# A change to a kernel

A Trainium2 kernel in raw Bass for eight cores. Each change is traced through the code before it is run; then its result is given, and at the end why.

## The inputs

The reference program's inputs, by name, type and shape, before any split over the cores:

~~~text
x: float32 [2, 1024, 256]
cond_1024: float32 [2, 256]
L0_cond_W: float32 [512, 512]
L0_cond_W_b: float32 [512]
L0_cond_U: float32 [512, 256]
L0_cond_U_b: float32 [256]
L0_attn_Wq: float32 [1024, 128]
L0_attn_Wk: float32 [256, 128]
L0_attn_Wv: float32 [256, 128]
L0_attn_Wo: float32 [256, 1024]
L0_attn_q_phase_angle: float32 [16]
L0_attn_alibi_log_slopes: float32 [16]
L0_cond2_W1: float32 [256, 256]
L0_cond2_b1: float32 [256]
L0_cond2_W2: float32 [256, 256]
L0_cond2_b2: float32 [256]
L0_ffn_Wg: float32 [8, 256]
L0_ffn_bg: float32 [8]
L0_ffn_W1: float32 [8, 64, 256]
L0_ffn_W2: float32 [8, 256, 64]
~~~

## The kernel

This version passes the check below. Parts that the changes do not touch are left out, as marked.

~~~python
from contextlib import ExitStack
import concourse.bass as bass
import numpy as np
from concourse import mybir
F32 = mybir.dt.float32
F16 = mybir.dt.float16
U32 = mybir.dt.uint32
I32 = mybir.dt.int32
ACT = mybir.ActivationFunctionType
ALU = mybir.AluOpType
AX = mybir.AxisListType
P = 128
# ... lines 13 to 27 left out
HEADS, GROUPS, HD = 16, 4, 64
REP = HEADS // GROUPS
INNER = HEADS * HD
IC = INNER // P
NB = T // P
KEY_CHUNKS = P // STEPS
QW = P // STRIPES
HALF_T = T // 2
SCORE_SCALE = HD ** -0.5
POS_SCALE = 16.0
PEAK_SCALE = 32.0
MASKED, MASK_STEP = -60000.0, 32.0
RING = 4
LAG = 3
ROUND = 1.5 * 2.0 ** 23
TURN = (6.28125, 0.0019340515136718750, 2 * np.pi - 6.28125 - 0.0019340515136718750)
PI_BELOW = 3.1415925
EXPERTS, RANK = 8, 64
ER = EXPERTS * RANK
MT = ER // P
QB = ROWS // P
FFN_SCALE = 2.0
# ... lines 50 to 55 stand in the diff
            return ctx.enter_context(nc.sbuf_tensor(name, shape, dt))
        kept = Kept()
        kept.ident = sb("ident", [P, P])
        kept.ident16 = sb("ident16", [P, P], F16)
        kept.big_ident, kept.ident_by_key = sb("big_ident", [P, P], F16), sb("ident_by_key", [P, P], F16)
        kept.hist_hi, kept.hist_lo = (sb(name, [P, KT, NB, STEPS, KEY_CHUNKS], F16) for name in ("hist_hi", "hist_lo"))
        kept.stripe_is = sb("stripe_is", [P, STRIPES])
        kept.x_rows = sb("x_rows", [P, KT, ROWS])
        kept.wq_hi, kept.wq_lo = sb("wq_hi", [P, INNER], F16), sb("wq_lo", [P, INNER], F16)
        kept.wkv_hi, kept.wkv_lo = sb("wkv_hi", [P, 2, GROUPS * HD], F16), sb("wkv_lo", [P, 2, GROUPS * HD], F16)
        kept.woT_hi, kept.woT_lo = sb("woT_hi", [P, IC, D], F16), sb("woT_lo", [P, IC, D], F16)
        kept.w1_hi, kept.w1_lo = sb("w1_hi", [P, KT, ER], F16), sb("w1_lo", [P, KT, ER], F16)
        kept.wg_hi, kept.wg_lo = sb("wg_hi", [P, KT, EXPERTS], F16), sb("wg_lo", [P, KT, EXPERTS], F16)
        kept.w2T_hi, kept.w2T_lo = sb("w2T_hi", [P, MT, D], F16), sb("w2T_lo", [P, MT, D], F16)
        kept.bg_wide = sb("bg_wide", [P, EXPERTS])
        kept.gate = sb("gate", [P, KT])
        kept.spread = sb("spread", [64, ER], F16)
        kept.expert_no = sb("expert_no", [P, EXPERTS])
        kept.mask_q = sb("mask_q", [P, P], F16)
        kept.mask_k = sb("mask_k", [P, QW], F16)
        kept.wo_raw, kept.w1_raw, kept.w2_raw = sb("wo_raw", [P, IC, D]), sb("w1_raw", [P, KT, ER]), sb("w2_raw", [P, MT, D])
        kept.wg_raw = sb("wg_raw", [P, KT, EXPERTS])
        kept.select = sb("select", [P, STRIPES, P], F16)
        kept.q_a = sb("q_a", [P, GROUPS, NB, REP, QW], F16)
# ... lines 80 to 88 stand in the diff
    def sem(name):
        return sems.enter_context(nc.semaphore(name))
    w_hi, w_lo = sb("w_hi", [P, 2 * KT, G3], F16), sb("w_lo", [P, 2 * KT, G3], F16)
    bias = sb("bias", [P, GT])
    scaled_bias = sb("scaled_bias", [P, GT])
    h0T = sb("h0T", [P, KT])
    xp_hi, xp_lo = sb("xp_hi", [P, GT, STEPS, CHUNKS], F16), sb("xp_lo", [P, GT, STEPS, CHUNKS], F16)
    wide = [P, KT, CHUNKS]
    starts = [sb(f"start{i}", wide) for i in range(3)]
    h32 = [sb(f"h32_{i}", wide) for i in range(2)]
    rh32, rh_hi, rh_lo = sb("rh32", wide), sb("rh_hi", wide, F16), sb("rh_lo", wide, F16)
    uh32, uh_hi, uh_lo = sb("uh32", wide), sb("uh_hi", wide, F16), sb("uh_lo", wide, F16)
    t32, t_hi, t_lo = sb("t32", wide), sb("t_hi", wide, F16), sb("t_lo", wide, F16)
    r_gate = sb("r_gate", wide)
    u_gate, u_not = [sb(f"u_gate{i}", wide) for i in range(3)], [sb(f"u_not{i}", wide) for i in range(2)]
    zeros = sb("zeros", [P, CHUNKS], F16)
    path = sb("path", [P, KT, STEPS + 1, CHUNKS], F16)
    off = sb("off", wide, F16)
    off_r, off_rh, off_u, off_z, off_c = (sb(name, wide, F16) for name in ("off_r", "off_rh", "off_u", "off_z", "off_c"))
    gap, ahead_of = sb("gap", wide), sb("ahead_of", wide)
    off_sq = sb("off_sq", wide)
    decay, miss, move = sb("decay", wide), sb("miss", wide), sb("move", wide)
# ... lines 111 to 117 left out
    def early_sb(name, shape, dt=F32):
        return beginning.enter_context(nc.sbuf_tensor(name, shape, dt))
# ... lines 120 to 142 left out
    banks = [ctx.enter_context(nc.psum_tensor(f"gru_bank{i}", [P, 512], F32)) for i in range(8)]
# ... lines 144 to 146 left out
    w_in = [[sem(f"w_in{n}_{part}") for part in ("W", "U")] for n in range(2)]
    angle_in, slope_in, small_in, bias_in, h0_in, wq_in, tables_in, stripe_in, rest_in, cond_in, late_in, ident_in, keys_in = (
        sem(name) for name in ("angle_in", "slope_in", "small_in", "bias_in", "h0_in", "wq_in", "tables_in", "stripe_in", "rest_in", "cond_in", "late_in", "ident_in", "keys_in"))
# ... lines 150 to 192 left out
        return a.rearrange("p (h a) -> p h a", a=1).broadcast_to((a.shape[0], a.shape[1], n))
    def sums(bank, l):
        return bank[(l // QUAD) % 2][:, :].rearrange("p (m q j) -> p m q j", m=KT, q=QUAD)[:, :, l % QUAD, :]
    off_bank = [cand_bank, side_bank]
    def off_at(n):
        return off_bank[n % 2][:, :].rearrange("p (s k j) -> p s k j", s=4, k=KT)[:, n // 2 % 4, :, :]
    def quad(a, n):
        return a[:, :, QUAD * n:QUAD * (n + 1), :]
    def four_sums(bank, n):
        return bank[n % 2][:, :].rearrange("p (k q j) -> p k q j", k=KT, q=QUAD)
    QUADS = STEPS // QUAD
    def until_settled(engine, name, one_pass):
        engine.wait_ge(verdict[name], 1)
        engine.sem_inc(verdict[name], -1)
        more = engine.value_load(unsettled[0:1, 0:1], min_val=0, max_val=P)
        with engine.If(more > 0):
            with engine.Fori(0, 2 * CHUNKS):
                again = engine.value_load(unsettled[0:1, 0:1], min_val=0, max_val=P)
                with engine.If(again > 0):
                    one_pass()
                    engine.wait_ge(verdict[name], 1)
# ... lines 214 to 223 stand in the diff
                         ins["xT"].rearrange("(k p) t -> p k t", p=P)[:, :, HALF_T * c:HALF_T * (c + 1)]).then_inc(x_in[c], 16)
        for name, at, part_in in zip(("W", "U"), W_PARTS, w_in[1]):
            sp.dma_start(w_raw[:, KT:2 * KT, at], ins[name][KT * P:2 * KT * P, :].rearrange("(k p) n -> p k n", p=P)).then_inc(part_in, 16)
        sp.dma_start(kept.ident16[:, :], ins["ident16"]).then_inc(ident_in, 16)
        sp.dma_start(kept.ident[:, :], ins["ident"]).then_inc(ident_in, 16)
        sp.dma_start(wkv_raw[:, 0, :], ins["wkT"]).then_inc(tables_in, 16)
        sp.dma_start(wkv_raw[:, 1, :], ins["wvT"]).then_inc(tables_in, 16)
        sp.dma_start(wq_raw[:, :, :, :].rearrange("p h d x -> p (h d x)"), ins["wqT"]).then_inc(wq_in, 16)
        sp.dma_start(kept.stripe_is[:, :], ins["stripe_is"].broadcast_to((P, STRIPES))).then_inc(stripe_in, 16)
        sp.dma_start(c_bias[:, :, :].rearrange("p l k -> p (l k)"), ins["c_bias"]).then_inc(small_in, 16)
        sp.dma_start(c1T[:, :, :], ins["c1T"].rearrange("(k p) n -> p k n", p=P)).then_inc(cond_in, 16)
        sp.dma_start(c2T[:, :, :], ins["c2T"].rearrange("(k p) n -> p k n", p=P)).then_inc(cond_in, 16)
        sp.dma_start(kept.wg_raw[:, :, :], ins["wgT"].rearrange("(k p) n -> p k n", p=P)).then_inc(late_in, 16)
        sp.dma_start(kept.w1_raw[:, :, :], ins["w1T"].rearrange("(k p) n -> p k n", p=P)).then_inc(late_in, 16)
        for n in range(2):
            sp.dma_start(kept.wo_raw[:, 4 * n:4 * n + 4, :], ins["woT"][512 * n:512 * (n + 1), :].rearrange("(c p) d -> p c d", p=P)).then_inc(late_in, 16)
        sp.dma_start(kept.w2_raw[:, :, :], ins["w2T"].rearrange("(m p) d -> p m d", p=P)).then_inc(late_in, 16)
        sp.dma_start(kept.bg_wide[:, :], ins["bg"].broadcast_to((P, EXPERTS))).then_inc(rest_in, 16)
        for k in range(KT):
            sp.dma_start(kept.x_rows[:, k, :], ins["xT_rows"][P * k:P * (k + 1), :]).then_inc(rest_in, 16)
        sp.dma_start(key_rows[64:P, :], ins["key_rows"]).then_inc(keys_in, 16)
        for to, name in ((ident_in_time, "big_ident"), (mask_q_in_time, "mask_q")):
            sp.dma_start(to[:, :], ins[name]).then_inc(keys_in, 16)
        for to, name in ((kept.big_ident, "big_ident"), (kept.mask_k, "mask_k"), (kept.spread, "spread")):
            sp.dma_start(to[:, :], ins[name]).then_inc(rest_in, 16)
        sp.dma_start(kept.expert_no[:, :], ins["expert_no"].broadcast_to((P, EXPERTS))).then_inc(rest_in, 16)
        sp.wait_ge(wq_in, 16)
        sp.wait_ge(tables_in, TABLES)
        sp.wait_ge(rest_in, REST)
# ... lines 253 to 260 stand in the diff
            nonlocal done
            op.then_inc(prepared, 1)
            done += 1
            pool.wait_ge(prepared, done)
        pool.wait_ge(angle_in, 16)
        step(G.tensor_scalar(whole_turns[:, :], angle[:, :], 1 / (2 * np.pi), ROUND, ALU.mult, ALU.add))
        step(G.tensor_scalar(whole_turns[:, :], whole_turns[:, :], ROUND, None, ALU.subtract))
        for part in TURN:
            step(G.tensor_scalar(cos[:, :], whole_turns[:, :], part, None, ALU.mult))
            step(G.tensor_tensor(angle[:, :], angle[:, :], cos[:, :], ALU.subtract))
        G.tensor_scalar(angle[:, :], angle[:, :], PI_BELOW, -PI_BELOW, ALU.min, ALU.max).then_inc(angles_set, 1)
        pool.wait_ge(bias_in, 16)
        G.tensor_scalar(scaled_bias[:, :], bias[:, :], WSCALE, None, ALU.mult).then_inc(bias_set, 1)
        step(G.memset(ones[:, :], 1.0))
        def x_high(c):
            pool.wait_ge(x_in[c], 16)
            at = slice(HALF_CHUNKS * c, HALF_CHUNKS * (c + 1))
            for k in range(KT):
                G.tensor_copy(xT_hi[:, k, :, at], xT[:, k, HALF_T * c:HALF_T * (c + 1)].rearrange("p (j l) -> p l j", l=STEPS)).then_inc(x_hi_set[c], 1)
        x_high(1)
        pool.wait_ge(x_hi_set[1], KT)
        pool.wait_ge(sines_set, 1)
# ... lines 283 to 293 left out
        def rotation():
            pool.wait_ge(wq_in, 16)
            for n in range(2):
# ... lines 297 to 302 left out
                pool.sem_inc(rotated, 1)
# ... lines 304 to 333 left out
        def history():
            for q in range(STEPS):
                pool.wait_ge(hist_hi_set, q + 1)
                G.tensor_tensor(kept.hist_lo[:, :, :, q, :], in_blocks(h32[q % 2][:, :, :]), kept.hist_hi[:, :, :, q, :], ALU.subtract).then_inc(hist_lo_set, 1)
            pool.sem_inc(hist_hi_set, -STEPS)
        def history_from_path():
            pool.wait_ge(path_set, 1 + STEPS)
            pool.wait_ge(off_r_set, 1)
            step(G.memset(miss_sq[:, :, :, :], 0.0))
            for q in range(STEPS):
                last = G.tensor_copy(kept.hist_hi[:, :, :, q, :], in_blocks(path[:, :, q + 1, :]))
            step(last)
        def sizes():
            pool.wait_ge(off_start_set, 2)
            step(G.tensor_scalar(off_sq[:, :, :], rest_up[:, :, 0, :], 1 / UP, None, ALU.mult))
            step(G.tensor_tensor(miss_sq[:, 1, :, :], off_sq[:, :, :], off_sq[:, :, :], ALU.mult))
            for q in range(STEPS - 1):
                pool.wait_ge(off_kept, q + 1)
                step(G.tensor_tensor(in_blocks(off_sq[:, :, :]), kept.hist_lo[:, :, :, q, :], kept.hist_lo[:, :, :, q, :], ALU.mult))
                step(G.tensor_tensor(miss_sq[:, 1, :, :], miss_sq[:, 1, :, :], off_sq[:, :, :], ALU.add))
            pool.sem_inc(off_seen, 1)
# ... lines 355 to 362 stand in the diff
        for name, at, part_in in zip(("W", "U"), W_PARTS, w_in[0]):
            act.dma_start(w_raw[:, 0:KT, at], ins[name][0:KT * P, :].rearrange("(k p) n -> p k n", p=P)).then_inc(part_in, 16)
        act.dma_start(h0T[:, :], ins["cond"]).then_inc(h0_in, 16)
        def weights_high(n, part):
            at = W_PARTS[part]
            act.wait_ge(w_in[n][part], 16)
            for k in range(KT * n, KT * (n + 1)):
                A(w_hi[:, k, at], w_raw[:, k, at], ACT.Copy, scale=WSCALE).then_inc(w_hi_set, 1)
        def x_high(c):
            act.wait_ge(x_in[c], 16)
            at = slice(HALF_CHUNKS * c, HALF_CHUNKS * (c + 1))
            for k in range(KT):
                A(xT_hi[:, k, :, at], xT[:, k, HALF_T * c:HALF_T * (c + 1)].rearrange("p (j l) -> p l j", l=STEPS), ACT.Copy).then_inc(x_hi_set[c], 1)
        act.wait_ge(angles_set, 1)
        A(sin[:, :], angle[:, :], ACT.Sin)
        A(half_sin[:, :], angle[:, :], ACT.Sin, scale=0.5).then_inc(sines_set, 1)
        act.wait_ge(slope_in, 16)
        A(slope[64:67, :], slope[64:67, :], ACT.Exp).then_inc(slope_exp_set, 1)
        act.wait_ge(bias_set, 1)
        A(table_out[:, :], scaled_bias[:, 0:1], ACT.Sigmoid)
        weights_high(0, 0)
# ... lines 384 to 391 left out
        def preparation():
            for j, (raw, hi, _) in enumerate(early):
# ... lines 394 to 454 left out
        def one_pass(first=0, beside=None, layers=None, kept_too=False, path_too=False):
# ... lines 456 to 468 left out
                    keep(q - 1)
                if path_too and q:
                    keep_path(q - 1)
                if beside is not None:
                    next(beside, None)
                if layers and q in layers:
                    layer(*layers[q])
            if kept_too:
                keep(count - 1)
            if path_too:
                keep_path(count - 1)
            act.sem_inc(r_sum, cold - count)
            for counted_up in (u_sum, c_sum_set):
                act.sem_inc(counted_up, -count)
        work = preparation()
        one_pass(STEPS - WARM, work)
        one_pass(0, work)
        one_pass(0, work, {LAYER_AT + 5: (0, c_sig), LAYER_AT + 10: (1, kept.gate)}, path_too=True)
        evaluate()
        for _ in work:
            pass
# ... lines 490 to 497 stand in the diff
            for k in range(KT * n, KT * (n + 1)):
                dve.wait_ge(w_hi_set, 2 * KT * n + KT * part + k % KT + 1)
                V.scalar_tensor_tensor(out=w_lo[:, k, at], in0=w_raw[:, k, at], scalar=WSCALE, in1=w_hi[:, k, at],
                                       op0=ALU.mult, op1=ALU.subtract).then_inc(w_split, 1)
        def x_low(c):
            for k in range(KT):
                dve.wait_ge(x_hi_set[c], k + 1)
                at = slice(HALF_CHUNKS * c, HALF_CHUNKS * (c + 1))
                V.tensor_tensor(xT_lo[:, k, :, at], xT[:, k, HALF_T * c:HALF_T * (c + 1)].rearrange("p (j l) -> p l j", l=STEPS),
                                xT_hi[:, k, :, at], ALU.subtract).then_inc(x_split, 1)
        V.memset(zeros[:, :], 0.0)
        V.memset(kept.v_hi[:, :, :, HD:2 * HD], 1.0).then_inc(warm_set, 1)
        V.memset(kept.v_lo[:, :, :, HD:2 * HD], 0.0)
        V.memset(move[:, :, 0], 0.0)
        weights_low(0, 0)
        x_low(0)
        x_low(1)
        weights_low(0, 1)
        dve.wait_ge(h0_in, 16)
        V.tensor_copy(starts[0][:, :, 0], h0T[:, :]).then_inc(start_set, 1)
        dve.wait_ge(bias_set, 1)
# ... lines 519 to 528 left out
        def warm_up():
# ... lines 530 to 554 left out
            dve.sem_inc(c_set, -WARM)
            for counted_up in (r_set, u_set, uh32_set, t32_set, h32_set):
                dve.sem_inc(counted_up, 1 - WARM)
# ... lines 558 to 619 left out
        def compare_off():
# ... lines 621 to 631 left out
            dve.sem_inc(compared, -3)
# ... lines 633 to 672 left out
        def take_off(precise):
            for counted_up in (r_set, u_set, c_set, h32_set, uh32_set, t32_set):
                dve.sem_inc(counted_up, -STEPS)
            if precise:
                dve.sem_inc(rh32_set, -STEPS)
        ends = h32[(STEPS - 1) % 2]
        moves = 0
        def correct(was, now, last):
# ... lines 681 to 694 left out
            dve.sem_inc(decay_set, 1 - STEPS)
        def compare():
# ... lines 697 to 703 left out
            dve.sem_inc(compared, -3)
        def conclude():
            dve.wait_ge(verdict["dve"], 1)
            dve.sem_inc(verdict["dve"], -1)
            V.tensor_copy(unsettled[:, :], side_bank[0:1, 0:1]).then_inc(verdict["dve"], 1)
            dve.wait_ge(verdict["dve"], 1)
            for name in ("pe", "act", "pool"):
                dve.sem_inc(verdict[name], 1)
        def last_pass():
# ... lines 713 to 715 left out
            dve.sem_inc(hist_lo_set, -STEPS)
            take_off(True)
            conclude()
        def again():
# ... lines 720 to 723 left out
            dve.sem_inc(compared, -2)
            V.tensor_tensor(t_lo[:, :, :], starts[-1][:, :, :], t_hi[:, :, :], ALU.subtract).then_inc(t_lo_set, 1)
            dve.sem_inc(t_hi_set, 1)
            last_pass()
        warm_up()
        for i in range(2):
            steps(starts[i], False, path_too=(i == 1))
            if i == 0:
                take_off(False)
            correct(starts[i], starts[i + 1], i == 1)
        off_start(starts[-1])
        take_off(False)
        evaluate()
        moves += 2
        aim(0)
        moves += 1
        dve.wait_ge(by_set, 3 * QUADS)
        linear_pass(0)
        dve.wait_ge(moved, moves)
        correct_off()
        aim(1)
        moves += 1
        linear_pass(1)
        dve.wait_ge(moved, moves)
# ... lines 748 to 755 stand in the diff
                MM(banks[0][0:HD, 0:GROUPS * HD], kept.v_hi[:, 0, 0, HD:2 * HD], kept.v_hi[:, 0, :, HD:2 * HD], start=True, stop=True)
        pe.wait_ge(warm_set, 1)
        pe.wait_ge(x_in[0], 16)
        keep_warm(36)
        for n, (c, m) in enumerate(units):
            if n >= 8:
                pe.wait_ge(xp_split, n - 7)
            cols, at = slice(P * m, P * (m + 1)), slice(HALF_STEPS * c, HALF_STEPS * (c + 1))
            for half in x_hi_set:
                pe.wait_ge(half, KT)
            for i, (w, x) in enumerate(((w_hi, xT_hi), (w_lo, xT_hi), (w_hi, xT_lo))):
                for k in range(KT):
                    pe.wait_ge(w_split if i == 1 else w_hi_set, KT * (m >= 2 * KT) + k + 1)
                    if i == 2:
                        pe.wait_ge(x_split, 2 * KT)
                    mm = MM(banks[n % 8][:, :], w[:, k, cols], x[:, k, at, :].rearrange("p l j -> p (l j)"), start=(k == 0 and i == 0), stop=(k == KT - 1 and i == 2))
            mm.then_inc(xp_sums, 1)
        pe.wait_ge(w_hi_set, 4 * KT)
        pe.wait_ge(w_split, 4 * KT)
        pe.wait_ge(ident_in, 32)
        pe.wait_ge(xp_split, len(units))
# ... lines 777 to 782 left out
        def products(bank, l, g, of, weights, fresh=False):
# ... lines 784 to 794 left out
        def take(work, count):
            for _, _mm in zip(range(count), work):
                pass
        def one_pass(precise, inputs=(xp_hi, xp_lo), first=0, beside=iter(())):
# ... lines 799 to 842 left out
            pe.sem_inc(t_hi_set, cold - count)
            pe.sem_inc(rh_hi_set, cold - count)
            pe.sem_inc(uh_hi_set, 1 + cold - count)
            if precise:
                for counted_up in (t_lo_set, rh_lo_set):
                    pe.sem_inc(counted_up, -count)
                pe.sem_inc(uh_lo_set, 1 - count)
# ... lines 850 to 888 left out
        def linear_pass(number):
            done = STEPS * number
            pe.wait_ge(rest_up_set, 1)
            for _ in rest_products(0):
# ... lines 893 to 927 left out
        def layers():
            for _ in range(LAYER_AT):
# ... lines 930 to 937 left out
                for m in range(KT):
                    for k in range(KT):
                        mm = MM(side_bank[:, m:m + 1], w[:, k, P * m:P * (m + 1)], rhs[:, k:k + 1],
                                start=(m == 0 and k == 0), stop=True, skip_group_check=True)
                        if m == k == KT - 1:
                            mm.then_inc(layer_sums, 1)
                        yield
        def check():
            pe.wait_ge(counted, 1)
            pe.sem_inc(counted, -1)
            MM(side_bank[0:1, 0:1], apart[:, :], ones[:, :], start=True, stop=True).then_inc(verdict["dve"], 1)
        def last_pass():
            one_pass(True)
            check()
        one_pass(False, (xp_hi,), STEPS - WARM)
        one_pass(False, (xp_hi,))
        one_pass(False, beside=layers())
        evaluate()
        linear_pass(0)
        linear_pass(1)
        keep_warm(8)
# ... lines 959 to 964 stand in the diff
    def sem(name):
        return sems.enter_context(nc.semaphore(f"att_{name}"))
    ident, ident16, big_ident, ident_by_key = kept.ident, kept.ident16, kept.big_ident, kept.ident_by_key
    q_a, k_a, v_hi, v_lo = kept.q_a, kept.k_a, kept.v_hi, kept.v_lo
    q_b, k_b = sb("q_b", [P, GROUPS, NB, REP, QW], F16), sb("k_b", [P, GROUPS, T], F16)
    hist_hi, hist_lo = kept.hist_hi, kept.hist_lo
    mine_hi, mine_lo = sb("mine_hi", [P, ROWS], F16), sb("mine_lo", [P, ROWS], F16)
    peak = sb("peak", [P, 2, GROUPS, NB])
    peak_late = sb("peak_late", [P, GROUPS, NB // 2])
    peak16 = sb("peak16", [P, GROUPS, NB], F16)
    probs = [sb(f"probs{i}", [P, 512]) for i in range(RING)]
    probs_hi = [sb(f"probs_hi{i}", [P, 512], F16) for i in range(RING)]
    probs_lo = [sb(f"probs_lo{i}", [P, 512], F16) for i in range(RING)]
    table_out = sb("att_table_out", [P, 1])
    prob_sums = [sb(f"prob_sums{i}", [P, 2, P]) for i in range(2)]
    share = [sb(f"share{i}", [P, 2, P]) for i in range(2)]
    att = sb("att", [P, IC, ROWS])
    att_hi, att_lo = sb("att_hi", [P, IC, ROWS], F16), sb("att_lo", [P, IC, ROWS], F16)
    x1T, fT = sb("x1T", [P, KT, ROWS]), sb("fT", [P, KT, ROWS])
    f_hi, f_lo = sb("f_hi", [P, KT, ROWS], F16), sb("f_lo", [P, KT, ROWS], F16)
    logits, top = sb("logits", [P, QB, EXPERTS]), sb("top", [P, QB, 8])
# ... lines 986 to 994 left out
    banks = [ctx.enter_context(nc.psum_tensor(f"att_bank{i}", [P, 512], F32)) for i in range(8)]
# ... lines 996 to 1025 left out
    parts_before = [sum(PARTS[kind] for kind, _, _ in sides[:j]) for j in range(len(sides) + 1)]
    copies_before = [sum(kind != "v" for kind, _, _ in sides[:j]) for j in range(len(sides) + 1)]
# ... lines 1028 to 1033 left out
    max_before = [PER_MAX * g + n for g in range(GROUPS) for n in (0, HALF_NB)] + [len(maxima)]
    beside = [[] for _ in tiles]
    before_tiles = [("max", i) for i in range(HALF_NB)] + [("row", 0)]
    for n, count in enumerate((3, 3, 2, 0, 1, 1, 2, 1, 1, 1, 1, 1, 1, 2) + (1,) * PER_GROUP * (GROUPS - 2)):
        done = HALF_NB + sum(op == "max" for ops in beside for op, _ in ops)
        beside[n] += [("max", i) for i in range(done, done + count)]
    beside[3] += [("row", 1)]
    for g in range(1, GROUPS):
        beside[PER_GROUP * (g - 1) + (9 if g == 1 else 8)].append(("row", 2 * g))
        beside[PER_GROUP * g + 2].append(("row", 2 * g + 1))
    turns = before_tiles + [op for ops in beside for op in ops]
    HALF_USED = [HALF_NB, PER_GROUP]
    def max_width(i):
        _, qb, c = maxima[i]
        return min(HALF_T, P * (qb + 1 - HALF_NB * c))
    def first_block(t):
        _, half, kb = tiles[t]
        return max(0, kb - HALF_NB * half)
    def tile_view(buffer, t):
        return buffer[:, 0:P * (HALF_NB - first_block(t))]
    def head_view(bank):
        return bank.rearrange("p (b h i) -> p h b i", b=HALF_NB, h=REP)
# ... lines 1056 to 1070 stand in the diff
            pool.wait_ge(att_hi_set, 2 * g + half + 1)
            G.tensor_tensor(att_lo[:, 2 * g:2 * g + 2, at], att[:, 2 * g:2 * g + 2, at], att_hi[:, 2 * g:2 * g + 2, at], ALU.subtract
                            ).then_inc(att_split, 1)
        def low_parts():
            parts = [(kept.wg_raw, kept.wg_hi, kept.wg_lo, slice(0, KT), slice(0, EXPERTS))]
            parts += [(kept.wo_raw, kept.woT_hi, kept.woT_lo, slice(c, c + 1), slice(0, D)) for c in range(IC)]
            parts += [(kept.w1_raw, kept.w1_hi, kept.w1_lo, slice(k, k + 1), slice(256 * n, 256 * (n + 1))) for k in range(KT) for n in range(2)]
            parts += [(kept.w2_raw, kept.w2T_hi, kept.w2T_lo, slice(m, m + 1), slice(0, D)) for m in range(MT)]
            for raw, hi, lo, row, at in parts:
                yield G.tensor_tensor(lo[:, row, at], raw[:, row, at], hi[:, row, at], ALU.subtract).then_inc(late_split, 1)
        LATE_FROM = 8
        late = low_parts()
        for t in range(len(tiles)):
            r, g, n = t % RING, t // PER_GROUP, t % PER_GROUP
            pool.wait_ge(probs_set, t + 1)
            if t >= RING:
                pool.wait_ge(probs_used, t - RING + 1)
            G.tensor_tensor(tile_view(probs_lo[r], t), tile_view(probs[r], t), tile_view(probs_hi[r], t), ALU.subtract
                            ).then_inc(probs_split, 1)
            if g and n in (FIRST_LOW, SECOND_LOW):
                outputs_low(g - 1, (FIRST_LOW, SECOND_LOW).index(n))
            elif t >= LATE_FROM:
# ... lines 1093 to 1100 stand in the diff
            kind, n, c = sides[j]
            bank = banks[SIDE_BANK[j]]
            act.wait_ge(side_sums, j + 1)
            if kind == "v":
                A(v_hi[:, 2 * n:2 * n + 2, :, 0:HD], bank[:, :].rearrange("p (a g d) -> p a g d", a=2, g=GROUPS), ACT.Copy,
                  scale=1 / WSCALE).then_inc(side_hi, 1)
            else:
                for e in range(2):
                    rows = bank[HD * e:HD * (e + 1), :]
                    if kind == "k":
                        A(k_a[0:HD, 2 * n + e, HALF_T * c:HALF_T * (c + 1)], rows, ACT.Copy, scale=1 / WSCALE).then_inc(side_hi, 1)
                    else:
                        A(q_a[0:HD, n, :, e:REP:2, :], rows.rearrange("p (b a i) -> p b a i", a=2, b=NB), ACT.Copy,
                          scale=1 / WSCALE).then_inc(side_hi, 1)
        def row(i):
            g, half = divmod(i, 2)
            act.wait_ge(row_turned, i + 1)
            A(q_a[96:97, g, HALF_NB * half:HALF_NB * (half + 1), :, :].rearrange("p b h i -> p (b h i)"),
              m_bank[turns.index(("row", i)) % 2][0:1, :], ACT.Copy).then_inc(row_set, 1)
        def pack(g, half):
            act.wait_ge(probs_used, PER_GROUP * g + HALF_USED[half])
            if g:
# ... lines 1123 to 1148 left out
                pack(g, 0)
            for op, i in beside[t]:
                if op == "row":
                    row(i)
        outputs_high(GROUPS - 1, 0)
        pack(GROUPS - 1, 1)
        A(table_out[:, :], ident[:, 0:1], ACT.Gelu)
        outputs_high(GROUPS - 1, 1)
        def hidden_of(q):
            act.wait_ge(h_sums, q + 1)
            A(hidden[:, q, :, :], by_tile(h_bank[q], MT), ACT.Gelu, scale=1 / WSCALE).then_inc(h_set, 1)
        for q in range(QB):
            at = slice(P * q, P * (q + 1))
            act.wait_ge(f_set, KT * (q + 1))
            A(f_hi[:, :, at], fT[:, :, at], ACT.Copy).then_inc(f_hi_set, 1)
        hidden_of(0)
        act.wait_ge(margin_set, 1)
        A(tanh[:, :], margin[:, :], ACT.Tanh, scale=0.5).then_inc(tanh_set, 1)
        hidden_of(1)
        act.wait_ge(weight_turned, 1)
        A(weightT[0:LOW_ROW + EXPERTS, :], turn_bank[0:LOW_ROW + EXPERTS, 0:ROWS], ACT.Copy).then_inc(weightT_set, 1)
# ... lines 1170 to 1177 stand in the diff
        for h, mine in enumerate((mine_hi, mine_lo)):
            V.tensor_copy(mine[:, :], mine_bank[:, ROWS * h:ROWS * (h + 1)]).then_inc(mine_set, 1)
        def side_low(j):
            kind, n, c = sides[j]
            bank = banks[SIDE_BANK[j]]
            at = slice(HALF_T * c, HALF_T * (c + 1))
            for e in range(PARTS[kind]):
                dve.wait_ge(side_hi, parts_before[j] + e + 1)
                if kind == "v":
                    to, of, high = v_lo[:, 2 * n:2 * n + 2, :, 0:HD], bank[:, :].rearrange("p (a g d) -> p a g d", a=2, g=GROUPS), v_hi[:, 2 * n:2 * n + 2, :, 0:HD]
                elif kind == "k":
                    to, of, high = k_b[0:HD, 2 * n + e, at], bank[HD * e:HD * (e + 1), :], k_a[0:HD, 2 * n + e, at]
                else:
                    to, of, high = (q_b[HD:P, n, :, e:REP:2, :],
                                    bank[HD * e:HD * (e + 1), :].rearrange("p (b a i) -> p b a i", a=2, b=NB),
                                    q_a[0:HD, n, :, e:REP:2, :])
                V.scalar_tensor_tensor(out=to, in0=of, scalar=1 / WSCALE, in1=high, op0=ALU.mult, op1=ALU.subtract).then_inc(side_lo, 1)
            if kind == "k":
                V.tensor_copy(k_b[HD:P, 2 * n:2 * n + 2, at], k_a[0:HD, 2 * n:2 * n + 2, at]).then_inc(side_copied, 1)
            elif kind == "q":
                V.tensor_copy(q_b[0:HD, n, :, :, :], q_a[0:HD, n, :, :, :]).then_inc(side_copied, 1)
# ... lines 1199 to 1286 left out
        dve.wait_ge(router, 5)
        V.tensor_tensor(lead[:, :, :], first[:, :, :], second[:, :, :], ALU.subtract).then_inc(router, 1)
        V.tensor_tensor(either[:, :, :], first[:, :, :], second[:, :, :], ALU.add).then_inc(router, 1)
        dve.wait_ge(router, 7)
        dve.wait_ge(tanh_set, 1)
        for to, done in ((weight_split16[:, :, 0:EXPERTS], weight_hi_set), (weight, weight_hi_set)):
            for q in range(QB):
                last = V.scalar_tensor_tensor(out=to[:, q, :], in0=lead[:, q, :], scalar=tanh[:, q:q + 1], in1=either[:, q, :],
                                              op0=ALU.mult, op1=ALU.add)
            last.then_inc(done, 1)
        dve.wait_ge(weight_hi_set, 2)
        V.tensor_tensor(weight_split16[:, :, LOW_ROW:LOW_ROW + EXPERTS], weight[:, :, :], weight_split16[:, :, 0:EXPERTS], ALU.subtract
                        ).then_inc(weight_split, 1)
        for q in range(QB):
            dve.wait_ge(h_set, q + 1)
            dve.wait_ge(weight_sums, q + 1)
            V.tensor_tensor(mixed[:, q, :, :], by_tile(w_bank[q], MT), hidden[:, q, :, :], ALU.mult).then_inc(mixed_set, 1)
        for q in range(QB):
            dve.wait_ge(mixed_hi_set, q + 1)
            V.tensor_tensor(mixed_lo[:, q, :, :], mixed[:, q, :, :], mixed_hi[:, q, :, :], ALU.subtract).then_inc(mixed_split, 1)
        for q in range(QB):
            at = slice(P * q, P * (q + 1))
# ... lines 1309 to 1316 stand in the diff
            bank = banks[SIDE_BANK[j]]
            blocks = slice(HALF_NB * c, HALF_NB * (c + 1))
            if j >= AHEAD:
                pe.wait_ge(side_lo, parts_before[bank_before(j) + 1])
                if SIDE_AT_TILE[j] >= PER_GROUP:
                    pe.wait_ge(att_set, 8)
            if kind == "k":
                cols = slice(P * n, P * (n + 1))
                for i, (w, h) in enumerate(((kept.wkv_hi, hist_hi), (kept.wkv_lo, hist_hi), (kept.wkv_hi, hist_lo))):
                    mm = MM(bank[:, :], w[:, 0, cols], h[:, POS, blocks, :, :].rearrange("p b l j -> p (b l j)"), start=i == 0, stop=i == 2)
            elif kind == "q":
                pe.wait_ge(mine_set, 2)
                for pair in range(2):
                    cols = slice(REP * HD * n + P * pair, REP * HD * n + P * (pair + 1))
                    for i, (w, h) in enumerate(((kept.wq_hi, mine_hi), (kept.wq_lo, mine_hi), (kept.wq_hi, mine_lo))):
                        mm = MM(bank[:, :].rearrange("p (b a i) -> p a b i", a=2, b=NB)[:, pair, :, :], w[:, cols], h[:, :], start=(pair == 0 and i == 0), stop=True,
                                skip_group_check=True)
            else:
                for a in range(2):
                    for i, (h, w) in enumerate(((hist_hi, kept.wkv_hi), (hist_hi, kept.wkv_lo), (hist_lo, kept.wkv_hi))):
                        mm = MM(bank[:, GROUPS * HD * a:GROUPS * HD * (a + 1)], h[:, TOK, 2 * n + a, :, :].rearrange("p l j -> p (l j)"), w[:, 1, :], start=(a == 0 and i == 0), stop=True,
# ... lines 1338 to 1423 left out
        def keep_warm(count, bank=s_bank[1]):
            for _ in range(count):
# ... lines 1426 to 1458 left out
        for q in range(QB):
            mm = MM(turn_bank[0:LOW_ROW + EXPERTS, P * q:P * (q + 1)], weight_split16[:, q, 0:LOW_ROW + EXPERTS], ident16[:, :],
                    start=q == 0, stop=True, skip_group_check=True)
        mm.then_inc(weight_turned, 1)
        keep_warm(4, y_bank[1])
        pe.wait_ge(weightT_set, 1)
        for q in range(QB):
            for m in range(MT):
                mm = MM(by_tile(w_bank[q], MT)[:, m, :], kept.spread[0:LOW_ROW + EXPERTS, P * m:P * (m + 1)],
                        weightT[0:LOW_ROW + EXPERTS, P * q:P * (q + 1)], start=m == 0, stop=True, skip_group_check=True)
            mm.then_inc(weight_sums, 1)
        for q in range(QB):
            if q == 0:
                keep_warm(11, y_bank[1])
            products = ((kept.w2T_hi, mixed_hi), (kept.w2T_lo, mixed_hi), (kept.w2T_hi, mixed_lo))
            pe.wait_ge(mixed_hi_set, q + 1)
            for i, (w, mix) in enumerate(products):
                if mix is mixed_lo:
                    pe.wait_ge(mixed_split, q + 1)
                for k in range(KT):
                    for m in range(MT):
# ... lines 1480 to 1485 stand in the diff
        "bg": (1, EXPERTS), "w1T": (D, ER), "w2T": (ER, D),
        "ident": (P, P), "expert_no": (1, EXPERTS), "stripe_is": (1, STRIPES)}
_INS16 = {"ident16": (P, P), "big_ident": (P, P), "key_rows": (P - HD, T), "mask_q": (P, P), "mask_k": (P, QW), "spread": (64, ER)}
def build_program(nc):
    ins = {name: nc.dram_tensor(f"in_{name}", shape, F32, kind="ExternalInput").ap() for name, shape in _INS.items()}
    ins |= {name: nc.dram_tensor(f"in_{name}", shape, F16, kind="ExternalInput").ap() for name, shape in _INS16.items()}
    out = nc.dram_tensor("outT", (D, ROWS), F32, kind="ExternalOutput").ap()
    build(nc, ins, out)
def constants():
    key_rows = np.zeros((P - HD, T), np.float16)
    key_rows[0:3] = POS_SCALE * np.arange(T)
    key_rows[32] = PEAK_SCALE
    spread = np.zeros((64, ER), np.float16)
    for row in (0, 32):
        spread[row:row + EXPERTS] = np.repeat(np.eye(EXPERTS), RANK, axis=1)
    return {"ident": np.eye(P, dtype=np.float32), "ident16": np.eye(P, dtype=np.float16),
            "big_ident": (MASK_STEP * np.eye(P)).astype(np.float16), "key_rows": key_rows, "spread": spread,
            "expert_no": np.arange(EXPERTS, dtype=np.float32).reshape(1, EXPERTS)}
def stripe_constants(s):
    queries, keys = STRIPES * np.arange(QW) + s, np.arange(P)
    mask = np.where(keys[None, :] > queries[:, None], MASKED, 0.0).astype(np.float16)
# ... lines 1507 to 1526 left out
    for core in range(CORES):
# ... lines 1528 to 1532 left out
    for core in range(CORES):
# ... lines 1534 to 1536 left out
~~~

## The check

Each version is built for the chip and then run in the instruction-level simulator with its race detector on. The run must end, and the outputs must be finite and agree with the reference within bounds. A version can fail by a data race, a semaphore race, a deadlock, NaN or inf, wrong values, a read of memory that it has not written, or a refusal by the build. The simulator fills memory that was never written with NaN and refuses most reads of bytes that still belong to an earlier tile.

## Change 1, to the kernel above

~~~diff
--- before.py
+++ after.py
@@ -50,6 +50,9 @@
 TOK, POS = 0, 1
 class Kept:
     pass
+class Programs:
+    def __init__(self, sync, pool, act, dve, pe):
+        self.sync, self.pool, self.act, self.dve, self.pe = sync, pool, act, dve, pe
 def build(nc, ins, out):
     with ExitStack() as ctx:
         def sb(name, shape, dt=F32):
@@ -80,9 +83,36 @@
         kept.k_a = sb("k_a", [P, GROUPS, T], F16)
         kept.v_hi, kept.v_lo = sb("v_hi", [P, NB, GROUPS, 2 * HD], F16), sb("v_lo", [P, NB, GROUPS, 2 * HD], F16)
         with ExitStack() as phase:
-            gru_phase(nc, phase, ctx, ins, kept)
+            recurrence = gru_phase(nc, phase, ctx, ins, kept)
         with ExitStack() as phase:
-            attention_phase(nc, phase, ctx, out, kept)
+            attention = attention_phase(nc, phase, ctx, out, kept)
+        loaded = ctx.enter_context(nc.semaphore("loaded"))
+        block = ctx.enter_context(nc.Block())
+        @block.sync
+        def _(sp):
+            recurrence.sync(sp)
+            sp.sem_inc(loaded, 1)
+            attention.sync(sp)
+        @block.gpsimd
+        def _(pool):
+            recurrence.pool(pool)
+            pool.wait_ge(loaded, 1)
+            attention.pool(pool)
+        @block.scalar
+        def _(act):
+            recurrence.act(act)
+            act.wait_ge(loaded, 1)
+            attention.act(act)
+        @block.vector
+        def _(dve):
+            recurrence.dve(dve)
+            dve.wait_ge(loaded, 1)
+            attention.dve(dve)
+        @block.tensor
+        def _(pe):
+            recurrence.pe(pe)
+            pe.wait_ge(loaded, 1)
+            attention.pe(pe)
 def gru_phase(nc, ctx, sems, ins, kept):
     def sb(name, shape, dt=F32):
         return ctx.enter_context(nc.sbuf_tensor(name, shape, dt))
@@ -214,10 +244,8 @@
                     engine.sem_inc(verdict[name], -1)
                 engine.nop()
             engine.nop()
-    block = ctx.enter_context(nc.Block())
     TABLES, REST, COND, LATE, KEYS = 16 * 2, 16 * 7, 16 * 2, 16 * 5, 16 * 3
-    @block.sync
-    def _(sp):
+    def run_sync(sp):
         sp.dma_start(angle[:, :], ins["angle"].broadcast_to((P, HEADS))).then_inc(angle_in, 16)
         for c in range(2):
             sp.dma_start(xT[:, :, HALF_T * c:HALF_T * (c + 1)],
@@ -253,8 +281,7 @@
         sp.wait_ge(keys_in, KEYS)
         sp.wait_ge(cond_in, COND)
         sp.wait_ge(late_in, LATE)
-    @block.gpsimd
-    def _(pool):
+    def run_pool(pool):
         G = nc.gpsimd
         done = 0
         def step(op):
@@ -355,8 +382,7 @@
         history_from_path()
         sizes()
         until_settled(pool, "pool", history)
-    @block.scalar
-    def _(act):
+    def run_act(act):
         A = nc.scalar.activation
         act.dma_start(bias[:, :], ins["gru_bias"]).then_inc(bias_in, 16)
         act.dma_start(slope[64:67, :], ins["log_slope"].broadcast_to((3, HEADS))).then_inc(slope_in, 16)
@@ -490,8 +516,7 @@
         for number in range(2):
             linear_pass(number)
         until_settled(act, "act", lambda: one_pass(kept_too=True))
-    @block.vector
-    def _(dve):
+    def run_dve(dve):
         V = nc.vector
         def weights_low(n, part):
             at = W_PARTS[part]
@@ -748,8 +773,7 @@
         compare_off()
         conclude()
         until_settled(dve, "dve", again)
-    @block.tensor
-    def _(pe):
+    def run_pe(pe):
         MM = nc.tensor.matmul
         def keep_warm(count):
             for _ in range(count):
@@ -959,6 +983,7 @@
         check()
         keep_warm(8)
         until_settled(pe, "pe", last_pass)
+    return Programs(run_sync, run_pool, run_act, run_dve, run_pe)
 def attention_phase(nc, ctx, sems, out, kept):
     def sb(name, shape, dt=F32):
         return ctx.enter_context(nc.sbuf_tensor(name, shape, dt))
@@ -1056,15 +1081,12 @@
     def block_view(columns):
         return columns.rearrange("p (b i) -> p b i", i=QW)
     FIRST_PACK, SECOND_PACK, FIRST_HIGH, SECOND_HIGH, FIRST_LOW, SECOND_LOW = 6, 2, 1, 8, 2, 9
-    block = ctx.enter_context(nc.Block())
-    @block.sync
-    def _(sp):
+    def run_sync(sp):
         for q in range(QB):
             sp.wait_ge(out_set, q + 1)
             sp.dma_start(out.rearrange("(m p) t -> p m t", p=P)[:, :, P * q:P * (q + 1)], outT[:, :, P * q:P * (q + 1)]).then_inc(stored, 16)
         sp.wait_ge(stored, 16 * QB)
-    @block.gpsimd
-    def _(pool):
+    def run_pool(pool):
         G = nc.gpsimd
         def outputs_low(g, half):
             at = slice(P * half, P * (half + 1))
@@ -1093,8 +1115,7 @@
                 next(late, None)
         for _ in late:
             pass
-    @block.scalar
-    def _(act):
+    def run_act(act):
         A = nc.scalar.activation
         A(table_out[:, :], ident[:, 0:1], ACT.Exp)
         def side_high(j):
@@ -1170,8 +1191,7 @@
         for q in range(QB):
             act.wait_ge(mixed_set, q + 1)
             A(mixed_hi[:, q, :, :], mixed[:, q, :, :], ACT.Copy).then_inc(mixed_hi_set, 1)
-    @block.vector
-    def _(dve):
+    def run_dve(dve):
         V = nc.vector
         V.memset(weight_split16[:, :, :], 0.0)
         dve.wait_ge(mine_sums, 1)
@@ -1309,8 +1329,7 @@
             dve.wait_ge(out_sums, q + 1)
             V.scalar_tensor_tensor(out=outT[:, :, at], in0=by_tile(out_bank[q], KT), scalar=1 / WSCALE, in1=x1T[:, :, at],
                                    op0=ALU.mult, op1=ALU.add).then_inc(out_set, 1)
-    @block.tensor
-    def _(pe):
+    def run_pe(pe):
         MM, turn = nc.tensor.matmul, nc.tensor.transpose
         def side(j):
             kind, n, c = sides[j]
@@ -1480,6 +1499,7 @@
                         mm = MM(by_tile(out_bank[q], KT)[:, k, :], w[:, m, P * k:P * (k + 1)], mix[:, q, m, :],
                                 start=(i == 0 and k == 0 and m == 0), stop=True, skip_group_check=True)
             mm.then_inc(out_sums, 1)
+    return Programs(run_sync, run_pool, run_act, run_dve, run_pe)
 _INS = {"xT": (D, T), "xT_rows": (D, ROWS), "cond": (P, KT), "W": (2 * D, 2 * D), "U": (2 * D, D), "gru_bias": (P, GT),
         "angle": (1, HEADS), "log_slope": (1, HEADS), "wqT": (P, INNER), "wkT": (P, GROUPS * HD),
         "wvT": (P, GROUPS * HD), "woT": (INNER, D), "c1T": (D, D), "c2T": (D, D), "c_bias": (P, 2 * KT), "wgT": (D, EXPERTS),
~~~

### Trace

1. The diff, hunk by hunk.
 - `Programs`: a new class that holds five functions.
 - `build`: both phase functions now return `Programs`. A new semaphore `loaded` and a single `nc.Block()` are created after both phase stacks have closed. Each engine runs its recurrence, then its attention. SP does `sp.sem_inc(loaded, 1)` in between, and the other four do `wait_ge(loaded, 1)`.
 - `gru_phase`: its Block is removed, and five decorated bodies become `run_sync`, `run_pool`, `run_act`, `run_dve`, `run_pe`.
 - `attention_phase`: the same.
 - No tensor, bank, shape or index changes.

2. What goes away is the boundary between two Blocks, where all five engines met. It separated three things: the SBUF that the first phase frees and the second reuses, the eight `gru_bank` banks from the eight `att_bank` banks, and writes to `kept` buffers from their attention readers. Each needs an order from the remaining semaphores.

3. Building. Phase stacks now close before any instruction is emitted, so `run_*` uses handles whose allocation has ended. The two phases get the addresses that they had before: phase one opens and closes, then phase two allocates from the same floor. Semaphores go into `sems`, which is the outer `ctx`, in both versions, so both sets already lived together under the limit. The new one is `loaded`, plus what the one Block needs. `nonlocal done` still binds to `done = 0` inside `run_pool`. Whether a closed handle stays usable is builder behaviour; the `beginning` stack suggests the pattern is in use already, but the line that closes it is left out.

4. `loaded` by hand: it starts at 0 and SP adds 1 once. Four engines wait for at least 1, and nobody clears it. One increment and one threshold leave no ambiguity. Can SP block? Before it stand waits on `wq_in` 16, `tables_in` 32, `rest_in` 112, `keys_in` 48, `cond_in` 32 and `late_in` 80. The `rest_in` DMAs are `bg_wide`, two `x_rows` if KT is 2, three constants and `expert_no`, which makes 7 × 16 = 112. `late_in` has wg, w1, two wo and w2, which makes 80. `keys_in` has three, 48. All are full totals, so SP proceeds, and `loaded` carries "all these bytes landed" to every engine. The Trainium skill's DMA page says only the full increment means that.

5. DMAs that SP does not wait for: `ident_in`, `stripe_in`, `small_in` and the ACT-issued ones. Attention's ACT begins with `A(table_out[:, :], ident[:, 0:1], ACT.Exp)`, which reads `kept.ident`. PE did `pe.wait_ge(ident_in, 32)` early in its recurrence; whether ACT inherits that depends on the next step.

6. Is there another meeting point at the end of the recurrence? PE runs `check()`, whose matmul gives `verdict["dve"]`. DVE's `conclude` waits for it, copies `side_bank[0:1, 0:1]` into `unsettled`, waits for that copy, and then does `dve.sem_inc(verdict[name], 1)` for pe, act and pool. Each of these begins `until_settled` with `engine.wait_ge(verdict[name], 1)`. So no engine enters attention before DVE has finished the recurrence and PE has completed `check`. `ident` thus reaches ACT through PE, DVE and the verdict.

7. Have ACT and Pool also finished by then? Pool's last recurrence work is `sizes()`. Each `step` waits for its own completion, and then `off_seen` is raised. `history_from_path` and the rotation precede it in program order. `miss_sq` is evidently an input to the comparison that DVE makes before `conclude`; the waiter on `off_seen` is left out. ACT ends with two linear passes whose results feed PE and DVE. ScalarE is strict FIFO by the Trainium skill's PSUM page, so a late result that DVE consumed covers its earlier table and weight copies. The individual waits lie in left-out lines. Nothing printed contradicts them.

8. PSUM. After `check()`, PE runs `keep_warm(8)`, writing `banks[0][0:HD, ...]`, with no wait behind it. Could ACT or DVE touch that physical bank in attention meanwhile? Their printed bank reads follow `mine_sums`, `side_sums` or `row_turned`, which PE raises later, and matmuls finish in program order. Conversely, PE's first attention matmul into a bank comes after the verdict, hence after DVE's read of `side_bank`. `keep_warm` reads only `v_hi[..., HD:2 * HD]`, while ACT's `side_high` writes `0:HD`.

9. SBUF reuse, first attention writes: ACT writes `att_table_out`, DVE does `V.memset(weight_split16[:, :, :], 0.0)`, and Pool waits for `probs_set`. By step 6 ordinary recurrence operands are spent. One access remains after the verdict: `engine.value_load(unsettled[0:1, 0:1], ...)` on each engine. DVE may go on while ACT or Pool has yet to load. Does an early attention tile cover `unsettled`? Its allocation is left out.

10. Estimating that, with KT = 2, T = 1024 and QW = 32: attention's `q_b`, `k_b`, mine, probs and their halves fill about the first 35 KiB. In the recurrence `w_hi`, `w_lo`, `xp_hi` and `xp_lo` alone are about 36 KiB, so `att_table_out` lands around `xp_lo`, which PE alone appears to read. If `unsettled` sits among the later small tiles, it lies opposite `att`, `att_hi` or later ones. Those are written after probability tiles that Pool has split, so after Pool's load. The early exception is `weight_split16`, a couple of hundred bytes near the end of attention. An overlap is possible, not shown.

11. Kept data. PE's reads of `hist_hi` and `hist_lo` follow the verdict and so Pool's copies into `hist_hi`, subject to step 7. Pool's `late` subtractions read `w1_raw` and its siblings, whose loads are covered by `loaded`, and the high halves; ACT's writes to both are covered by ACT's order. `mask_k`, `spread`, `expert_no` and `x_rows` are covered by `rest_in`.

12. Repeat path: if `unsettled` is positive, every engine loops with a fresh `verdict` per pass, so the same meeting holds on exit. No recurrence semaphore is reused by attention, whose names carry `att_`.

13. Forecast: the verdict handshake and `loaded` together take over most of the removed barrier. The riskiest access is the `unsettled` load against DVE's first memset, closed only by placement; a data race there or in an unseen tail operation is the main alternative. A pass is the likelier result.

Verdict before the run: it passes the check (chance of passing: 66 in 100).

### Result

The version passed the check. It also gave the right result on a Trainium2 chip.

## Why change 1 passed

A near version failed with a data race:

~~~text
RaceCondition: Single-core race (core 0)
READ(big_ident) without proper synchronization with prior op WRITE(big_ident) that updates rest_in to 64, but this READ only waited on rest_in >= 48. The prior op is SDMA packets on HWDGE queue of SP (qSPDynamicHW) engines 0,1,2,3,4,5,6,7,8,9,10,11,12,13,14,15 (#25 on engine 0).
Prior Instruction I-77 :  SP DMACopy out=[dt.float16@big_ident_set:[[128, 128], [1, 128]]] in=[dt.float16@in_big_ident_set:[[128, 128], [1, 128]]] queue=qSPDynamicHW mode=Copy oob_is_err=True cce_op=AluOpType.bypass single_packet=False ant_dge_precooked=True  update:S[rest_in]+=16
[cut]
~~~

From that version to this one:

~~~diff
--- before.py
+++ after.py
@@ -87,24 +87,30 @@
         with ExitStack() as phase:
             attention = attention_phase(nc, phase, ctx, out, kept)
+        loaded = ctx.enter_context(nc.semaphore("loaded"))
         block = ctx.enter_context(nc.Block())
         @block.sync
         def _(sp):
             recurrence.sync(sp)
+            sp.sem_inc(loaded, 1)
             attention.sync(sp)
         @block.gpsimd
         def _(pool):
             recurrence.pool(pool)
+            pool.wait_ge(loaded, 1)
             attention.pool(pool)
         @block.scalar
         def _(act):
             recurrence.act(act)
+            act.wait_ge(loaded, 1)
             attention.act(act)
         @block.vector
         def _(dve):
             recurrence.dve(dve)
+            dve.wait_ge(loaded, 1)
             attention.dve(dve)
         @block.tensor
         def _(pe):
             recurrence.pe(pe)
+            pe.wait_ge(loaded, 1)
             attention.pe(pe)
 def gru_phase(nc, ctx, sems, ins, kept):
~~~

The removed Block boundary used to carry SP's waits to the engines that read the loaded buffers. The most exposed place is a `kept` buffer that SP loads in the recurrence and another engine first reads in attention.

The code gives the order on `rest_in`: `bg_wide` raises it to 16, the two `x_rows` loads to 32 and 48, `big_ident` to 64, `mask_k` to 80, `spread` to 96 and `expert_no` to 112. The near version's message shows the same count: the write of `big_ident` "updates rest_in to 64", while the read "only waited on rest_in >= 48". On `rest_in`, that reader had waited for nothing beyond the count that ends with `x_rows`. The cut message does not print the reading instruction.

The differing lines close this. SP passes `sp.wait_ge(rest_in, REST)`, with REST = `16 * 7` = 112, and only then runs `sp.sem_inc(loaded, 1)`. Pool, ACT, DVE and PE each wait for `loaded` before attention. The same order covers the `late_in` buffers, although no printed message names them.

The rule that only the full increment means that all data landed comes from the Trainium skill's DMA page. Compute order across the old boundary rests likely on the verdict handshake and on left-out waits.

The trace in hindsight. The forecast was right. Step 4 decided it: full DMA totals at SP, passed on through `loaded`.

Step 6 is false in "no engine enters attention before DVE has finished the recurrence": `run_sync` has no verdict wait, so SP may enter early; it then stops at `sp.wait_ge(out_set, q + 1)`. Step 9's "on each engine" and step 12's "every engine loops" fail likewise: four engines call `until_settled`, SP does not. Step 11 omits `big_ident`, the buffer the near run names, though step 4 counts its load. Step 5's list of loads without an SP wait is incomplete: SP also never waits for `angle_in`, `x_in` or its half of `w_in`. The printed waits on these stand in Pool's and ACT's recurrence code, and on `x_in[0]` also in PE's.

Steps 3, 7 and 10 rested on left-out lines or estimates. The pass shows that the closed handles build and that the detector found no race at `unsettled`; where that buffer lies stays unprinted.

To carry over. When two Blocks are merged, list every DMA whose full wait stood only on SP before the old boundary, and check that each engine reading those buffers later still receives that wait, here through one semaphore raised after all the totals.
